# A change to a kernel

A Trainium2 kernel in raw Bass. Each change is traced through the code before it is run; then its result is given, and at the end why.

## The inputs

From the reference program:

~~~python
kernel_name = 'mk_metaformer_d1_conv_nchw256_r2_008c9d'
~~~

The reference program's inputs, by name, type and shape:

~~~text
x: float32 [4, 128, 32, 32]
L0_conv_qkv_cmp_w: float32 [128, 384]
L0_conv_qkv_cmp_b: float32 [384]
L0_conv_qkv_slc_w: float32 [128, 384]
L0_conv_qkv_slc_b: float32 [384]
L0_conv_cmpk_w1: float32 [2048, 256]
L0_conv_cmpk_b1: float32 [256]
L0_conv_cmpk_w2: float32 [256, 128]
L0_conv_cmpk_b2: float32 [128]
L0_conv_cmpv_w1: float32 [2048, 256]
L0_conv_cmpv_b1: float32 [256]
L0_conv_cmpv_w2: float32 [256, 128]
L0_conv_cmpv_b2: float32 [128]
L0_conv_pos_embed: float32 [1, 16, 128]
L0_conv_win_qkv_w: float32 [128, 384]
L0_conv_win_qkv_b: float32 [384]
L0_conv_win_proj_w: float32 [128, 128]
L0_conv_win_proj_b: float32 [128]
L0_conv_win_bias_table: float32 [169, 4]
L0_conv_proj_cmp_w: float32 [128, 128]
L0_conv_proj_cmp_b: float32 [128]
L0_conv_proj_slc_w: float32 [128, 128]
L0_conv_proj_slc_b: float32 [128]
L0_conv_gate_w1: float32 [128, 32]
L0_conv_gate_b1: float32 [32]
L0_conv_gate_w2: float32 [32, 3]
L0_conv_gate_b2: float32 [3]
L0_ffn_Wr: float32 [128, 8]
L0_ffn_br: float32 [8]
L0_ffn_ln_g: float32 [8, 128]
L0_ffn_ln_b: float32 [8, 128]
L0_ffn_W1: float32 [8, 128, 512]
L0_ffn_b1: float32 [8, 512]
L0_ffn_W2: float32 [8, 512, 128]
L0_ffn_b2: float32 [8, 128]
~~~

## The kernel

This version passes the check below. Parts that the changes do not touch are left out, as marked.

~~~python
import concourse.bass as bass
from concourse import mybir
from contextlib import ExitStack
F32 = mybir.dt.float32
U32 = mybir.dt.uint32
ALU = mybir.AluOpType
ACT = mybir.ActivationFunctionType
AX = mybir.AxisListType
B, C, H, W = 4, 128, 32, 32
N = H * W
NT = N // 128
HEADS, HD = 4, 32
SCALE = HD ** -0.5
KS = 4
NPOS = KS * KS
NBH = (H - KS) // 2 + 1
NB = NBH * NBH
M0, M1 = 128, NB - 128
NSEL = 16
NBLK = (H // KS) * (W // KS)
WS = 7
GRID = 5
WTOK = WS * WS
GH = C // 4
SIDE = 2 * WS - 1
NWIN = GRID * GRID
NPAIR = (NWIN + 1) // 2
NGRP = (NPAIR + 1) // 2
E, HF = 8, 512
HC = HF // 128
EPS_C, EPS_T = 1e-6, 1e-5
T_LAG = 2
NRING = T_LAG + 1
O_LAG = 6
PW_LAG, OW_LAG = 2, 3
SEL_STEP = NGRP - 1
WPARTS = [(0, 10), (10, 10), (20, 5)]
ROW = C + 2
CAP = B * N + 128
NTILE = 2 * B * N // 128 + E
AHEAD = 2
NTAB = NTILE + 4
NPAD = NTAB - 2 * B * N // 128
ZROWS = 2 * B * N + (E + NPAD) * 128
WPK = HF + HC * C + HC + 2
O_W2, O_B1, O_G, O_LB = HF, 2 * HF, 2 * HF + HC, 2 * HF + HC + 1
WX = WPK + C
TSTEP = 32
COLS = ["bq_c", "bk_c", "bv_c", "bq_s", "bk_s", "bv_s", "bq_w", "bk_w", "b1k0", "b1k1", "b1v0", "b1v1",
        "b2k", "gate_b1", "gate_b2", "br", "m0", "m1", "j", "j128"]
COL = {n: i for i, n in enumerate(COLS)}
COL_POS = len(COLS)
COL_DEST = COL_POS + NPOS
NCOL = COL_DEST + 2 * NT
ROW_BVW, ROW_B2V, ROW_PROJ, ROW_IOTA, ROW_BASE, ROW_STEP = 0, 128, 256, 640, 648, 656
NROW = ROW_STEP + TSTEP
def psum_plan():
    plan, uses, at = {}, [0] * 8, [0]
    def fill(*names, pair=False):
        if pair and at[0] % 2:
            at[0] += 1
        for name in names:
            bank = at[0] % 8
            plan[name] = (bank, uses[bank])
            uses[bank] += 1
            at[0] += 1
    fill("xt0", "xt1", "xh0", "xh1", "kc0", "kc1", "vc0", "vc1", "qc0", "qc1", "gh0", "gh1",
         "kw0", "kw1", "kw2", "qw0", "qw1", "qw2", "gz0", "gz1", "gt", "mk0", "mk1", "mv0", "mv1", "k2")
    fill(*(f"vw{g}" for g in range(NGRP)))
    fill("v2")
    for s in "cs":
# ... lines 72 to 97 left out
def pairs_of(g):
    return [p for p in (2 * g, 2 * g + 1) if p < NPAIR]
def pair_rows(p):
    return 64 * (len(windows_of(p)) - 1) + WTOK
def group_shape(g):
    return HEADS * len(pairs_of(g)), pair_rows(2 * g)
def windows_of(p):
    return [w for w in (2 * p, 2 * p + 1) if w < NWIN]
def build(nc, x, wqkv_c, wqkv_s, wqkv_w, w1k, w1v, w2k, w2v, gate_w1, gate_w2, projs, wr, fw1, fw2, fb1,
          fgb, fb2, bias_tab, cols_d, rows_d, ident_d, before_d, pad_d, xs_d, z_d, t_d, out):
    plan, uses = psum_plan()
    DVE_LINKS = 80
    with ExitStack() as ctx:
        def sb(name, shape, dt=F32):
            return ctx.enter_context(nc.sbuf_tensor(name, shape, dt))
        def sem(name):
            return ctx.enter_context(nc.semaphore(name))
# ... lines 115 to 124 left out
        wr_sb = sb("wr_sb", [128, E])
        fw_sb = sb("fw_sb", [128, E, WPK])
        before = sb("before", [128, 128])
        ones = sb("ones", [128, 128])
# ... lines 129 to 133 left out
        def col(name, p0=0, p1=128):
            return cols[p0:p1, COL[name]:COL[name] + 1]
# ... lines 136 to 163 left out
              for v in (r_P[:, 0:HEADS * 256], r_P[:, HEADS * 256:2 * HEADS * 256], r_gh[:, :])]
        t_tok = r_P[:, 0:N].rearrange("p (t c) -> p t c", t=NT)
        R = sb("R", [128, 2 * HEADS * N])
        PT = R[:, :].rearrange("p (a h n) -> p a h n", a=2, h=HEADS)
        at = [0]
        def part(n):
            at[0] += n
            return R[:, at[0] - n:at[0]]
        tw = part(3 * 392).rearrange("p (r n) -> p r n", r=3)
        ew = part(3 * 392).rearrange("p (r n) -> p r n", r=3)
        ptw = part(4 * 512).rearrange("p (r h n) -> p r h n", r=4, h=HEADS)
        xg = part(NSEL * NPOS).rearrange("p (k s) -> p k s", k=NSEL)
        kdup = part(2 * NSEL * NPOS).rearrange("p (k a s) -> p k a s", k=NSEL, a=2)
        kflip = part(2 * NSEL * NPOS).rearrange("p (k a s) -> p k a s", k=NSEL, a=2)
        khalf = part(NSEL * NPOS).rearrange("p (k s) -> p k s", k=NSEL)
        vselT = part(NSEL * NPOS)
        at[0] = 0
        gz = R[:, 0:N]
        at[0] = N
        pj = part(6 * C).rearrange("p (r n) -> p r n", r=2)
        xtT = part(N)
        pay = part(2 * NT * ROW).rearrange("p (k t c) -> p k t c", k=2, t=NT)
        xt_tok = r_xhat[:, :].rearrange("p (t c) -> p t c", t=NT)
        at[0] = 0
        wx = part(4 * WX).rearrange("p (r n) -> p r n", r=4)
        xrow = part(4 * ROW).rearrange("p (r n) -> p r n", r=4)
        wd = part(4 * 2).rearrange("p (r n) -> p r n", r=4)
        xe = part(2 * C).rearrange("p (r n) -> p r n", r=2)
        hT = part(2 * HF).rearrange("p (r c n) -> p r c n", r=2, c=HC)
        yb = part(C)
        yrow = part(4 * C).rearrange("p (r n) -> p r n", r=4)
        steps = part(E * TSTEP).rearrange("p (e s) -> p e s", e=E)
        cnt = part(E)
        ntl = part(E)
        upto = part(E)
        past = part(2 * E)[0:NTAB, :].rearrange("p (k e) -> p k e", k=2)
        tab = part(2)[0:NTAB, :]
        tabf = part(2)
        tab_i = part(2 * NTAB)[0:1, :].bitcast(U32).rearrange("p (k j) -> p k j", k=2)
        tailf = part(E)[0:1, :]
        tail_i = part(E)[0:1, :].bitcast(U32)
        t_all = w1k_sb[:, :, :].rearrange("p s n -> p (s n)")
        b2_all = w1v_sb[:, 0:4, :].rearrange("p s n -> p (s n)")
        zz = kbdw[:, :, :].rearrange("p h m -> p (h m)")[:, 0:4 * N].rearrange("p (r k n) -> p r k n", r=2, k=2)
        xo = w1v_sb[:, 4:12, :].rearrange("p s n -> p (s n)").rearrange("p (r n) -> p r n", r=2)
        stats = sb("stats", [128, NT, 6])
        mv = sb("mv", [128, NT, 2])
        rstd = sb("rstd", [128, NT])
        vpe = sb("vpe", [128, NT])
        gtok = sb("gtok", [128, NT, 3])
        ge = sb("ge", [128, NT, 3])
        nmx = sb("nmx", [128, NRING, HEADS])
        Z = sb("Z", [128, NRING, HEADS])
        rZ = sb("rZ", [128, NRING, HEADS])
        nmw = sb("nmw", [128, 3, 2 * HEADS])
        Zw = sb("Zw", [128, 3, 2 * HEADS])
# ... lines 220 to 240 left out
        ps = ctx.enter_context(nc.psum_tensor("ps", [128, 8 * 512], F32))
        bank_full = [sem(f"bank_full{i}") for i in range(8)]
        bank_read = [sem(f"bank_read{i}") for i in range(8)]
        const_in, proj_in, wk_in, wv_in = sem("const_in"), sem("proj_in"), sem("wk_in"), sem("wv_in")
        w2_in, win_in, tail_in, ffn_in = sem("w2_in"), sem("win_in"), sem("tail_in"), sem("ffn_in")
        bias_in = sem("bias_in")
        x_in, out_done = sem("x_in"), [sem(f"out_done{i}") for i in range(2)]
# ... lines 248 to 257 left out
        xt_ready, xn_ready = sem("xt_ready"), sem("xn_ready")
        ldif_ready, lexp_ready, picks_ready = sem("ldif_ready"), sem("lexp_ready"), sem("picks_ready")
        t_ready, t_stored = sem("t_ready"), sem("t_stored")
        pay_ready, pay2_ready, scattered = sem("pay_ready"), sem("pay2_ready"), sem("scattered")
        dve_done = sem("dve_done")
        cnt_full, cnt_ready, table_step = sem("cnt_full"), sem("cnt_ready"), sem("table_step")
        tail_ready, tab_ready, tab_full, table_in = sem("tail_ready"), sem("tab_ready"), sem("tab_full"), sem("table_in")
# ... lines 265 to 267 left out
        y_full, yb_ready, y_ready, wd_ready = sem("y_full"), sem("yb_ready"), sem("y_ready"), sem("wd_ready")
        y_out = [sem(f"y_out{i}") for i in range(4)]
        zz_in = [sem(f"zz_in{i}") for i in range(2)]
        sum_half, sum_ready, wx_ready, dest_ready, res_full, xo_ready, place_free = (
            sem(n) for n in ("sum_half", "sum_ready", "wx_ready", "dest_ready", "res_full", "xo_ready", "place_free"))
        def bank(name):
            k = plan[name][0]
            return ps[:, 512 * k:512 * k + 512]
        def free_for(b, name):
            k, n = plan[name]
            return bank_read[k], b * uses[k] + n + 1
        def filled(b, name):
            k, n = plan[name]
            return bank_full[k], b * uses[k] + n + 1
        def copied(b, name):
            k, n = plan[name]
            return bank_read[k], b * uses[k] + n + 2
        def full_sem(name):
            return bank_full[plan[name][0]]
        def read_sem(name):
            return bank_read[plan[name][0]]
        def window(w):
            r, c = divmod(w, GRID)
            return WS * r, min(WS, H - WS * r), WS * c, min(WS, W - WS * c)
        def keys_to_blocks(eng, ops, b, i):
# ... lines 293 to 296 left out
            for h in range(HEADS):
# ... lines 298 to 302 left out
                else:
                    last = ops.tensor_scalar(dst, src, col("bk_w", p0, p1), None, ALU.add)
            last.then_inc(read_sem(name), 1)
        def hid(r):
            return ps[:, 512 * (2 + r % 2):512 * (2 + r % 2) + 512]
        def turned(r):
            return ps[:, 512 * (r % 2):512 * (r % 2) + C]
        def outputs(r):
            return ps[:, 512 * (4 + r % 2):512 * (4 + r % 2) + C]
        block = ctx.enter_context(nc.Block())
        @block.sync
        def _(sp):
            sp.dma_start(x_sb[:, :], x[0, :, :]).then_inc(x_in, 16)
            sp.dma_start(ident[:, :], ident_d).then_inc(const_in, 16)
            sp.dma_start(cols[:, :], cols_d).then_inc(const_in, 16)
            sp.dma_start(rows[:, :], rows_d[0, :].partition_broadcast(128)).then_inc(const_in, 16)
            sp.dma_start(qkvc_sb[:, :], wqkv_c).then_inc(proj_in, 16)
            sp.dma_start(qkvw_sb[:, :], wqkv_w).then_inc(proj_in, 16)
            sp.wait_ge(zeroed, 5)
            for j in range(2):
                sp.dma_start(wbias[64 * j:64 * j + WTOK, :, :].rearrange("p h m -> p (h m)"), bias_tab).then_inc(bias_in, 16)
            sp.dma_start(w1k_sb[:, :, :], w1k.rearrange("(c s) n -> c s n", s=NPOS)).then_inc(wk_in, 16)
            sp.dma_start(w1v_sb[:, :, :], w1v.rearrange("(c s) n -> c s n", s=NPOS)).then_inc(wv_in, 16)
            sp.dma_start(w2k_sb[:, :, :], w2k.rearrange("(a p) n -> p a n", p=128)).then_inc(w2_in, 16)
            sp.dma_start(w2v_sb[:, :, :], w2v.rearrange("(a p) n -> p a n", p=128)).then_inc(w2_in, 16)
            sp.dma_start(qkvs_sb[:, :], wqkv_s).then_inc(tail_in, 16)
            sp.dma_start(proj_sb[:, :, :], projs.rearrange("a p n -> p a n")).then_inc(tail_in, 16)
            sp.dma_start(wr_sb[:, :], wr).then_inc(tail_in, 16)
            sp.dma_start(before[:, :], before_d).then_inc(tail_in, 16)
            sp.dma_start(fw_sb[:, :, 0:HF], fw1.rearrange("e p n -> p e n")).then_inc(ffn_in, 16)
            for c in range(HC):
                sp.dma_start(fw_sb[:, :, O_W2 + C * c:O_W2 + C * c + C],
                             fw2[:, C * c:C * c + C, :].rearrange("e p n -> p e n")).then_inc(ffn_in, 16)
            sp.dma_start(fw_sb[:, :, O_B1:O_B1 + HC], fb1).then_inc(ffn_in, 16)
            sp.dma_start(fw_sb[:, :, O_G:O_G + 2], fgb).then_inc(ffn_in, 16)
            sp.dma_start(xs_d[E * CAP:E * CAP + NPAD * 128, :], pad_d[E * 128:(E + NPAD) * 128, :]).then_inc(pad_in, 16)
            def select_tokens(b):
                sp.wait_ge(xblk_ready, b + 1)
                sp.wait_ge(sel_ready, b + 1)
                sp.nop(nofuse=True)
                for i in range(NSEL):
                    idx = sp.value_load(topc[0:1, i:i + 1], min_val=0, max_val=NBLK - 1)
                    sp.dma_start(xg[:, i, :], xblk[:, bass.ds(idx, 1), :].rearrange("p a s -> p (a s)")).then_inc(xg_in, 16)
            def store_t(b):
                sp.wait_ge(t_ready, b + 1)
                sp.dma_start(t_d[bass.ds(b, 1), :, :].rearrange("a p n -> (a p) n") if not isinstance(b, int) else t_d[b, :, :],
                             r_P[:, 0:N]).then_inc(t_stored, 16)
            with sp.Fori(1, B) as b:
                sp.wait_ge(*filled(b - 1, "xt1"))
                sp.dma_start(x_sb[:, :], x[bass.ds(b, 1), :, :].rearrange("a p n -> (a p) n")).then_inc(x_in, 16)
                select_tokens(b - 1)
                store_t(b - 1)
            select_tokens(B - 1)
            sp.wait_ge(*copied(B - 1, "mv1"))
            sp.dma_start(b2_all, fb2[0, :].partition_broadcast(128)).then_inc(table_in, 16)
            store_t(B - 1)
            sp.wait_ge(t_stored, 16 * B)
            sp.dma_start(t_all.rearrange("p (b n) -> p b n", b=B), t_d.rearrange("b p n -> p b n")).then_inc(t_in, 16)
            sp.wait_ge(tail_ready, 1)
            for e in range(E):
                row = sp.value_load(tail_i[0:1, e:e + 1], min_val=0, max_val=E * CAP - 128)
                sp.dma_start(xs_d[bass.ds(row, 128), :], pad_d[128 * e:128 * e + 128, :]).then_inc(pad_in, 16)
            sp.wait_ge(pad_in, 16 * (E + 1))
            sp.wait_ge(scattered, 16 * 2 * NT * B)
            sp.wait_ge(tab_ready, 2)
            def load_rows(i, k):
                row = sp.value_load(tab_i[0:1, 1, bass.ds(4 * i + k, 1)],
                                    min_val=0, max_val=E * CAP + (NPAD - 1) * 128)
                sp.dma_start(xrow[:, k, :], xs_d[bass.ds(row, 128), :]).then_inc(xrow_in[k], 16)
            for k in range(4):
                load_rows(0, k)
# ... lines 374 to 391 left out
        def _(pool):
# ... lines 393 to 404 left out
            def inverse_root(b, k):
                pool.wait_ge(var_ready, b * 3 + k + 1)
                gp.tensor_tensor(rstd[:, :], vpe[:, :], minus_half[:, :], ALU.pow).then_inc(rstd_ready, 1)
# ... lines 408 to 425 left out
            def windows(b):
                for g in range(NGRP + 1):
# ... lines 428 to 433 left out
                    if g >= 1:
# ... lines 435 to 438 left out
                        gp.tensor_tensor(v, v, rZw[0:np_, k, 0:n].unsqueeze(2).to_broadcast([np_, n, WTOK]),
                                         ALU.mult).then_inc(wprob_ready, 1)
                inverse_root(b, 1)
                inverse_root(b, 2)
            def scatter_rows(b):
                for k in range(2):
                    pool.wait_ge(pay2_ready if k else pay_ready, b + 1)
                    pool.nop(nofuse=True)
                    for t in range(NT):
                        gp.indirect_dma_start(xs_d, bass.IndirectOffsetOnAxis(pos[:, NT * k + t:NT * k + t + 1], 0),
                                              pay[:, k, t, :], None).then_inc(scattered, 16)
            head(0)
            with pool.Fori(0, B - 1) as b:
# ... lines 452 to 460 left out
            def weight_and_place(i, n):
                k, turn = n % 4, i + n // 4
                pool.wait_ge(xrow_in[k], 16 * turn + 16)
                if not isinstance(turn, int) or turn > 0:
                    pool.wait_ge(y_out[k], 16 * turn)
                pool.nop(nofuse=True)
                gp.tensor_copy(wd[:, k, :], xrow[:, k, C:C + 2]).then_inc(wd_ready, 1)
            def outputs_out(i):
                for r in range(4):
                    weight_and_place(i, r + 1)
                    pool.wait_ge(wd_ready, 4 * i + r + 1)
                    pool.wait_ge(y_ready, 4 * i + r + 3)
                    pool.nop(nofuse=True)
                    gp.indirect_dma_start(z_d, bass.IndirectOffsetOnAxis(wd[:, r, 1:2].bitcast(U32), 0),
                                          yrow[:, r, :], None).then_inc(y_out[r], 16)
            weight_and_place(0, 0)
            outputs_out(0)
# ... lines 478 to 480 left out
        def _(act):
            sc = nc.scalar
            with act.Fori(0, B) as b:
                act.wait_ge(const_in, 48)
                for i in range(2):
                    act.wait_ge(*filled(b, f"xt{i}"))
                    sc.activation(x_tok[:, 4 * i:4 * i + 4, :].rearrange("p t c -> p (t c)"), bank(f"xt{i}"),
                                  ACT.Copy).then_inc(read_sem(f"xt{i}"), 1)
                for i in range(2):
                    act.wait_ge(*filled(b, f"xh{i}"))
                    sc.activation(xhatT[:, 16 * i:16 * i + 16, :].rearrange("p r c -> p (r c)"), bank(f"xh{i}"),
                                  ACT.Copy).then_inc(read_sem(f"xh{i}"), 1)
                for i in range(2):
                    act.wait_ge(*filled(b, f"kc{i}"))
                    sc.activation(kcT[:, 16 * i:16 * i + 16, :].rearrange("p r c -> p (r c)"), bank(f"kc{i}"),
                                  ACT.Identity, bias=col("bk_c")).then_inc(read_sem(f"kc{i}"), 1)
                for i in range(2):
                    act.wait_ge(*filled(b, f"gh{i}"))
                    sc.activation(gh[:, 512 * i:512 * i + 512], bank(f"gh{i}"), ACT.Gelu,
                                  bias=col("gate_b1")).then_inc(read_sem(f"gh{i}"), 1)
                keys_to_blocks(act, sc, b, 1)
                for i in (0, 2):
                    w0, nw = WPARTS[i]
                    act.wait_ge(*filled(b, f"qw{i}"))
                    sc.activation(qwT[:, w0 * WTOK:(w0 + nw) * WTOK], bank(f"qw{i}")[:, 0:nw * WTOK],
                                  ACT.Identity, bias=col("bq_w")).then_inc(read_sem(f"qw{i}"), 1)
                for i in range(2):
                    act.wait_ge(*filled(b, f"gz{i}"))
                    sc.activation(gz[0:3, 512 * i:512 * i + 512], bank(f"gz{i}")[0:3, :], ACT.Identity,
                                  bias=col("gate_b2", 0, 3)).then_inc(read_sem(f"gz{i}"), 1)
                act.wait_ge(*filled(b, "gt"))
                sc.activation(ge[:, :, :].rearrange("p t g -> p (t g)"), bank("gt")[:, 0:3 * NT], ACT.Exp,
                              scale=-1.0).then_inc(read_sem("gt"), 1)
                for name, h, bias in (("mk", hk, "b1k"), ("mv", hv, "b1v")):
                    for a in range(2):
                        act.wait_ge(*filled(b, f"{name}{a}"))
                        sc.activation(h[:, a, :], bank(f"{name}{a}")[:, 0:NB], ACT.Gelu,
                                      bias=col(f"{bias}{a}")).then_inc(read_sem(f"{name}{a}"), 1)
                act.wait_ge(*filled(b, "k2"))
                for h in range(HEADS):
                    q = slice(HD * h, HD * h + HD)
                    last = sc.activation(kbd[q, h, 0:NB], bank("k2")[q, 0:NB], ACT.Identity,
                                         bias=col("b2k", HD * h, HD * h + HD))
                last.then_inc(read_sem("k2"), 1)
                def exps(s, base, t, m):
                    act.wait_ge(max_ready, b * 2 * NT + base + t + 1)
                    for h in range(HEADS):
                        name = f"S{s}{t}{'ab'[h // 2]}"
                        last = sc.activation(Pb[t % NRING][:, h, 0:m], bank(name)[:, (h % 2) * m:(h % 2) * m + m], ACT.Exp,
                                             bias=nmx[:, t % NRING, h:h + 1], accum_out=Z[:, t % NRING, h:h + 1])
                        if h % 2:
                            last.then_inc(read_sem(name), 1)
                def second_chunk(s, t, m1):
                    name = f"T{s}{t}b"
                    act.wait_ge(*filled(b, name))
                    dst = PT[0:m1, 1, :, 128 * t:128 * t + 128]
                    src = bank(name)[0:m1, :].rearrange("p (h n) -> p h n", h=HEADS)
                    if s == "c":
                        sc.activation(dst, src, ACT.Copy, accum_out=impacc[0:m1, 1, t:t + 1]).then_inc(read_sem(name), 1)
                    else:
                        sc.activation(dst, src, ACT.Copy).then_inc(read_sem(name), 1)
                act.wait_ge(place_free, b + 1)
                for t in range(NT + T_LAG):
                    if t < NT:
# ... lines 545 to 547 left out
                for g in range(NGRP + OW_LAG):
                    if g < NGRP:
                        n, np_ = group_shape(g)
                        act.wait_ge(wsub_ready, b * NGRP + g + 1)
                        sc.activation(ew[0:np_, g % 3, 0:n * WTOK], tw[0:np_, g % 3, 0:n * WTOK], ACT.Exp)\
                          .then_inc(wexp_ready, 1)
                    if 0 <= g - PW_LAG < NGRP:
                        for p in pairs_of(g - PW_LAG):
                            np_ = pair_rows(p)
                            act.wait_ge(*filled(b, f"PW{p}"))
                            sc.activation(ptw[0:WTOK, p % 4, :, 0:np_],
                                          bank(f"PW{p}")[0:WTOK, :].rearrange("p (h n) -> p h n", h=HEADS)[:, :, 0:np_],
                                          ACT.Copy).then_inc(read_sem(f"PW{p}"), 1)
                act.wait_ge(*filled(b, "vt"))
                sc.activation(v_sb[:, :, :].rearrange("p a c -> p (a c)"), bank("vt")[:, 0:2 * C],
                              ACT.Copy).then_inc(read_sem("vt"), 1)
                for t in range(NT + T_LAG):
                    if t < NT:
                        exps("s", NT, t, 256)
                    if t >= T_LAG:
                        second_chunk("s", t - T_LAG, 128)
                for i in range(2):
                    act.wait_ge(*filled(b, f"tt{i}"))
                    sc.activation(xtT[:, 512 * i:512 * i + 512], bank(f"tt{i}"), ACT.Copy)\
                      .then_inc(read_sem(f"tt{i}"), 1)
                for i in range(2):
                    act.wait_ge(*filled(b, f"rl{i}"))
                    sc.activation(gz[0:E, 512 * i:512 * i + 512], bank(f"rl{i}")[0:E, :], ACT.Identity,
                                  bias=col("br", 0, E)).then_inc(read_sem(f"rl{i}"), 1)
                act.wait_ge(ldif_ready, b + 1)
                sc.activation(ldif[:, 1, :], ldif[:, 0, :], ACT.Exp).then_inc(lexp_ready, 1)
                act.wait_ge(xn_ready, 2 * b + 2)
                sc.activation(pay[:, 1, :, 0:C], pay[:, 0, :, 0:C], ACT.Copy).then_inc(pay2_ready, 1)
            def hidden(r, n):
                act.wait_ge(h_full, n)
                for c in range(HC):
                    last = sc.activation(hT[:, r % 2, c, :], hid(r)[:, C * c:C * c + C], ACT.Gelu,
                                         bias=wx[:, r, O_B1 + c:O_B1 + c + 1])
                last.then_inc(h_ready, 1)
            hidden(0, 1)
            with act.Fori(0, NTILE // 4) as i:
                for r in range(4):
                    hidden((r + 1) % 4, 4 * i + r + 2)
            for b in range(B):
                k = b % 2
                if b >= 2:
                    act.wait_ge(out_done[k], 16 * (b // 2))
                for j in range(2):
                    act.wait_ge(res_full, 2 * b + j + 1)
                    sc.activation(xo[:, k, 512 * j:512 * j + 512], ps[:, 512 * (2 * b + j):512 * (2 * b + j) + 512], ACT.Copy)\
                      .then_inc(xo_ready, 1)
                act.wait_ge(xo_ready, 2 * b + 2)
                act.dma_start(out[b, :, :], xo[:, k, :]).then_inc(out_done[k], 16)
        @block.vector
        def _(dve):
            ve = nc.vector
            for k in range(8):
                ve.memset(ps[:, 512 * k:512 * k + 512], 0.0).then_inc(bank_read[k], 1)
            for t in (NT, 0):
                ve.memset(cum[:, t, :], 0.0).then_inc(y_ready, 1)
            dve.wait_ge(y_ready, 2)
            dve.wait_ge(const_in, 48)
            ve.tensor_copy(dest[:, :], cols[:, COL_DEST:COL_DEST + 2 * NT]).then_inc(dest_ready, 1)
            with dve.Fori(0, B) as b:
                links = [0]
                def link(ins):
                    links[0] += 1
                    ins.then_inc(dve_done, 1)
                    dve.wait_ge(dve_done, b * DVE_LINKS + links[0])
                def normalise(k, src, dst, eps, ready):
# ... lines 618 to 625 left out
                    link(last)
                    ve.tensor_scalar(vpe[:, :], mv[:, :, 1], eps, None, ALU.add).then_inc(var_ready, 1)
                    dve.wait_ge(rstd_ready, b * 3 + k + 1)
                    for t in range(NT):
                        last = ve.tensor_scalar(dst[:, t, :], src[:, t, :], mv[:, t, 0:1], rstd[:, t:t + 1],
                                                ALU.subtract, ALU.mult)
                        if t % 4 == 3:
                            last.then_inc(ready, 1)
# ... lines 634 to 639 left out
                for s in range(NPOS):
                    r, c = divmod(s, KS)
                    ve.tensor_scalar(kp[:, s, :].rearrange("p (r c) -> p r c", r=NBH),
                                     kcT[:, r:r + 2 * NBH - 1:2, c:c + 2 * NBH - 1:2],
                                     cols[:, COL_POS + s:COL_POS + s + 1], None, ALU.add).then_inc(kp_ready, 1)
                for i in range(2):
                    dve.wait_ge(*filled(b, f"vc{i}"))
                    ve.tensor_scalar(vcT[:, 16 * i:16 * i + 16, :].rearrange("p r c -> p (r c)"), bank(f"vc{i}"),
                                     col("bv_c"), None, ALU.add).then_inc(read_sem(f"vc{i}"), 1)
                def queries(name, bias):
                    for i in range(2):
                        dve.wait_ge(*filled(b, f"{name}{i}"))
                        ve.tensor_scalar(qT[:, 512 * i:512 * i + 512], bank(f"{name}{i}"), col(bias), SCALE,
                                         ALU.add, ALU.mult).then_inc(read_sem(f"{name}{i}"), 1)
                queries("qc", "bq_c")
                keys_to_blocks(dve, ve, b, 0)
# ... lines 656 to 658 left out
                ve.tensor_scalar(qwT[:, w0 * WTOK:(w0 + nw) * WTOK], bank("qw1")[:, 0:nw * WTOK],
                                 col("bq_w"), None, ALU.add).then_inc(read_sem("qw1"), 1)
                dve.wait_ge(*copied(b, "gt"))
                link(ve.tensor_scalar(ge[:, :, :], ge[:, :, :], 1.0, None, ALU.add))
# ... lines 663 to 674 left out
                def maxima(s, t, m):
                    dve.wait_ge(*filled(b, f"S{s}{t}a"))
                    dve.wait_ge(*filled(b, f"S{s}{t}b"))
                    k = plan[f"S{s}{t}a"][0]
                    v = ps[:, 512 * k:512 * k + 1024].rearrange("p (a n) -> p a n", a=2)[:, :, 0:2 * m]
                    ve.tensor_reduce(nmx[:, t % NRING, :].rearrange("p (a h) -> p a h", a=2),
                                     v.rearrange("p a (h m) -> p a h m", h=2), AX.X, ALU.max, negate=True)\
                      .then_inc(max_ready, 1)
                def divide(s, t, m):
                    dve.wait_ge(*copied(b, f"S{s}{t}b"))
                    link(ve.reciprocal(rZ[:, t % NRING, :], Z[:, t % NRING, :]))
                    for h in range(HEADS):
                        v = Pb[t % NRING][:, h, 0:m]
                        last = ve.tensor_scalar(v, v, rZ[:, t % NRING, h:h + 1],
                                                None, ALU.mult)
                    last.then_inc(prob_ready, 1)
                def first_chunk(s, t):
                    name = f"T{s}{t}a"
                    dve.wait_ge(*filled(b, name))
                    dst = PT[:, 0, :, 128 * t:128 * t + 128]
                    src = bank(name).rearrange("p (h n) -> p h n", h=HEADS)
                    if s == "c":
                        ve.tensor_scalar(dst, src, 1.0, None, ALU.mult, ALU.add,
                                         accum_out=impacc[:, 0, t:t + 1]).then_inc(read_sem(name), 1)
                    else:
                        ve.tensor_copy(dst, src).then_inc(read_sem(name), 1)
                def branch_output(s, i, dst):
                    dve.wait_ge(*filled(b, f"O{s}{i}"))
                    ve.tensor_copy(dst[:, 512 * i:512 * i + 512], bank(f"O{s}{i}")).then_inc(read_sem(f"O{s}{i}"), 1)
                def tiles(s, m, dst):
                    for t in range(NT + T_LAG):
                        if t < NT:
                            maxima(s, t, m)
                        if 1 <= t <= NT:
                            divide(s, t - 1, m)
                        if t >= T_LAG:
                            first_chunk(s, t - T_LAG)
                        if t == O_LAG + 1:
                            branch_output(s, 0, dst)
# ... lines 714 to 721 left out
                def top_blocks():
# ... lines 723 to 733 left out
                    link(ve.max_index(topi[0:1, 8:16], top[0:1, 8:16], imprun[0:1, 1, :]))
                    ve.tensor_scalar(topc[0:1, :], topi[0:1, :], float(NBLK - 1), None, ALU.min).then_inc(sel_ready, 1)
                def flip(name, bias):
                    dve.wait_ge(*filled(b, name))
                    ve.tensor_scalar(kdup[:, :, :, :],
                                     bank(name)[:, 0:NSEL * NPOS].rearrange("p (k s) -> p k s", s=NPOS)
                                     .unsqueeze(2).to_broadcast([128, NSEL, 2, NPOS]),
                                     col(bias), None, ALU.add).then_inc(read_sem(name), 1)
                    dve.wait_ge(*copied(b, name))
                    link(ve.transpose(kflip[:, :, :, :].rearrange("p k a s -> p (k a s)"),
                                      kdup[:, :, :, :].rearrange("p k a s -> p (k a s)")))
                    link(ve.tensor_scalar(khalf[:, :, :], kflip[:, :, 0, :], col("m0"), None, ALU.mult))
                def selected_keys():
                    flip("ks", "bk_s")
                    for h in range(HEADS):
                        p0, p1 = HD * h, HD * h + HD
                        last = ve.scalar_tensor_tensor(
                            out=kbd[p0:p1, h, :].rearrange("p (k i) -> p k i", i=NPOS), in0=kflip[p0:p1, :, 1, :],
                            scalar=col("m1", p0, p1), in1=khalf[p0:p1, :, :], op0=ALU.mult, op1=ALU.add)
                    last.then_inc(kbd_sel_ready, 1)
                    dve.wait_ge(kbd_sel_ready, b + 1)
                def selected_values():
                    flip("vs", "bv_s")
                    ve.scalar_tensor_tensor(
                        out=vselT[:, :].rearrange("p (k i) -> p k i", i=NPOS), in0=kflip[:, :, 1, :],
                        scalar=col("m1"), in1=khalf[:, :, :], op0=ALU.mult, op1=ALU.add).then_inc(vselT_ready, 1)
                dve.wait_ge(bias_in, 32)
                for g in range(NGRP + OW_LAG):
                    if g < NGRP:
# ... lines 763 to 765 left out
                        if n > HEADS:
                            ve.scalar_tensor_tensor(
# ... lines 768 to 770 left out
                                .to_broadcast([np_, 2, HEADS * WTOK]),
                                op0=ALU.mult, op1=ALU.add).then_inc(read_sem(f"SW{g}"), 1)
                        else:
                            ve.scalar_tensor_tensor(
                                out=tw[0:np_, k, 0:m], in0=bank(f"SW{g}")[0:np_, 0:m], scalar=SCALE,
                                in1=wbias[0:np_, :, :].rearrange("p h m -> p (h m)"),
                                op0=ALU.mult, op1=ALU.add).then_inc(read_sem(f"SW{g}"), 1)
                        dve.wait_ge(*copied(b, f"SW{g}"))
                        ve.tensor_reduce(nmw[0:np_, k, 0:n], tw[0:np_, k, 0:m].rearrange("p (a m) -> p a m", m=WTOK),
# ... lines 780 to 837 left out
                dve.wait_ge(lexp_ready, b + 1)
                link(ve.tensor_scalar(ldif[:, 2, :], ldif[:, 1, :], 1.0, None, ALU.add))
                link(ve.reciprocal(wtop[:, 0, :], ldif[:, 2, :]))
                for t in range(NT):
                    link(ve.tensor_tensor(cum[:, t + 1, :], cum[:, t, :], picks[:, t, :], ALU.add))
                link(ve.tensor_tensor(wtop[:, 1, :], wtop[:, 0, :], ldif[:, 1, :], ALU.mult))
                ve.tensor_copy(pay[:, :, :, C], wtop[:, :, :]).then_inc(picks_ready, 1)
                dve.wait_ge(dest_ready, b + 1)
                ve.tensor_copy(pay[:, :, :, C + 1].bitcast(U32), dest[:, :].rearrange("p (k t) -> p k t", k=2))
                ve.tensor_scalar(dest[:, :], dest[:, :], float(N), None, ALU.add).then_inc(dest_ready, 1)
                dve.wait_ge(*filled(b, "rk"))
                ve.tensor_tensor(rkb[:, :, :], bank("rk")[:, 0:NT * E].rearrange("p (t e) -> p t e", e=E),
# ... lines 850 to 853 left out
                for i in range(2):
                    last = ve.tensor_tensor(oneh[:, i, :, :], oneh[:, i, :, :], rkb[:, :, :], ALU.mult)
                link(last)
                link(ve.tensor_reduce(posf[:, :, :], oneh[:, :, :, :], AX.X, ALU.add))
# ... lines 858 to 860 left out
            def step(ins):
                done[0] += 1
                ins.then_inc(table_step, 1)
                dve.wait_ge(table_step, done[0])
            dve.wait_ge(cnt_full, 1)
            step(ve.tensor_copy(cnt[:, :], ps[:, 512 * 6:512 * 6 + E]))
            step(ve.tensor_tensor(tailf[:, :], cnt[0:1, :], rows[0:1, ROW_BASE:ROW_BASE + E], ALU.add))
            ve.tensor_copy(tail_i[:, :], tailf[:, :]).then_inc(tail_ready, 1)
            step(ve.tensor_tensor(steps, cnt[:, :].unsqueeze(2).to_broadcast([128, E, TSTEP]),
                                  rows[:, ROW_STEP:ROW_STEP + TSTEP].unsqueeze(1).to_broadcast([128, E, TSTEP]), ALU.is_gt))
            step(ve.tensor_reduce(ntl[:, :], steps, AX.X, ALU.add))
            step(ve.tensor_copy(upto[:, 0:1], ntl[:, 0:1]))
            for e in range(1, E):
                step(ve.tensor_tensor(upto[:, e:e + 1], upto[:, e - 1:e], ntl[:, e:e + 1], ALU.add))
            step(ve.tensor_scalar(past[:, 0, :], upto[0:NTAB, :], col("j", 0, NTAB), None, ALU.is_le))
            step(ve.tensor_scalar(past[:, 1, :], ntl[0:NTAB, :], -128.0, float(CAP), ALU.mult, ALU.add))
            step(ve.tensor_tensor(past[:, 1, :], past[:, 1, :], past[:, 0, :], ALU.mult))
            step(ve.tensor_reduce(tabf[0:NTAB, :], past[:, :, :], AX.X, ALU.add))
            ve.tensor_scalar(tab[:, 0:1], tabf[0:NTAB, 0:1], float(E - 1), None, ALU.min)
            ve.tensor_tensor(tab[:, 1:2], tabf[0:NTAB, 1:2], col("j128", 0, NTAB), ALU.add).then_inc(tab_ready, 1)
            dve.wait_ge(tab_full, 1)
            ve.tensor_copy(tab_i[:, :, :], ps[0:1, 512 * 7:512 * 7 + 2 * 128].rearrange("p (k j) -> p k j", k=2)[:, :, 0:NTAB])\
              .then_inc(tab_ready, 1)
            dve.wait_ge(tab_ready, 2)
            def expert_input(i, n):
                r = n % 4
                e = dve.value_load(tab_i[0:1, 0, bass.ds(4 * i + n, 1)], min_val=0, max_val=E - 1)
                ve.tensor_copy(wx[:, r, 0:WPK], fw_sb[:, bass.ds(e, 1), :].rearrange("p a n -> p (a n)"))
                ve.tensor_copy(wx[:, r, WPK:WX], b2_all[:, bass.ds(e * C, C)]).then_inc(wx_ready, 1)
                dve.wait_ge(tr_full, 4 * i + n + 1)
                dve.wait_ge(wx_ready, 4 * i + n + 1)
                ve.tensor_scalar(xe[:, r % 2, :], turned(r), wx[:, r, O_G:O_G + 1], wx[:, r, O_LB:O_LB + 1],
                                 ALU.mult, ALU.add).then_inc(xe_ready, 1)
            def tiles4(i):
                for r in range(4):
                    expert_input(i, r + AHEAD)
                    dve.wait_ge(y_full, 4 * i + r + 1)
                    ve.tensor_tensor(yb, outputs(r), wx[:, r, WPK:WX], ALU.add).then_inc(yb_ready, 1)
                    dve.wait_ge(wd_ready, 4 * i + r + 1)
                    if not isinstance(i, int):
                        dve.wait_ge(y_out[r], 16 * i)
                    dve.wait_ge(yb_ready, 4 * i + r + 1)
                    ve.tensor_scalar(yrow[:, r, :], yb, wd[:, r, 0:1], None, ALU.mult).then_inc(y_ready, 1)
            dve.wait_ge(ffn_in, 16 * (HC + 3))
            dve.wait_ge(table_in, 16)
            for n in range(AHEAD):
                expert_input(0, n)
            tiles4(0)
            with dve.Fori(1, NTILE // 4) as i:
                tiles4(i)
            dve.wait_ge(t_in, 16)
            for b in range(B):
                k = b % 2
                dve.wait_ge(zz_in[k], 32 * (b // 2) + 32)
                ve.tensor_tensor(zz[:, k, 0, :], zz[:, k, 0, :], zz[:, k, 1, :], ALU.add).then_inc(sum_half, 1)
                dve.wait_ge(sum_half, b + 1)
                ve.tensor_tensor(zz[:, k, 0, :], zz[:, k, 0, :], t_all[:, N * b:N * b + N], ALU.add).then_inc(sum_ready, 1)
        @block.tensor
        def _(pe):
            mm, tr = nc.tensor.matmul, nc.tensor.transpose
            with pe.Fori(0, B) as b:
                def transposes(name, srcs, k, m):
                    pe.wait_ge(*free_for(b, name))
                    for j, src in enumerate(srcs):
                        last = tr(bank(name)[0:m, k * j:k * j + k], src, ident[0:k, 0:k])
                    last.then_inc(full_sem(name), 1)
                pe.wait_ge(const_in, 48)
                pe.wait_ge(x_in, b * 16 + 16)
# ... lines 929 to 934 left out
                def project(name, weights, rhs, n, m=128):
                    pe.wait_ge(*free_for(b, name))
                    dst = bank(name)[0:m, 0:n]
                    mm(dst, weights, rhs, start=True, stop=True).then_inc(full_sem(name), 1)
                def pixels(i):
                    return xhatT[:, 16 * i:16 * i + 16, :]
# ... lines 941 to 1006 left out
                def branch_output(s, i, chunks):
                    for k in "ab":
                        pe.wait_ge(*copied(b, f"T{s}{4 * i + 3}{k}"))
                    name = f"O{s}{i}"
                    pe.wait_ge(*free_for(b, name))
                    for a, m in enumerate(chunks):
                        for h in range(HEADS):
                            last = mm(bank(name)[HD * h:HD * h + HD, :], v_sb[0:m, a, HD * h:HD * h + HD],
                                      PT[0:m, a, h, 512 * i:512 * i + 512], start=(a == 0), stop=(a == 1))
                    last.then_inc(full_sem(name), 1)
# ... lines 1017 to 1102 left out
                for t in range(NT):
                    name = f"pj{t}"
                    pe.wait_ge(*free_for(b, name))
                    for i, src in enumerate((ocT[:, 128 * t:128 * t + 128], osT[:, 128 * t:128 * t + 128],
                                             owT[:, 128 * t:128 * t + 128])):
                        last = mm(bank(name)[:, C * i:C * i + C], src, proj_sb[:, i, :], start=True, stop=True)
                    last.then_inc(full_sem(name), 1)
                for i in range(2):
# ... lines 1111 to 1123 left out
                pe.wait_ge(*free_for(b, "rk"))
                mm(bank("rk")[:, 0:NT * E], before[:, :], picks[:, :, :], start=True, stop=False)
                mm(bank("rk")[:, 0:NT * E], ones[:, :], cum[:, 0:NT, :], start=False, stop=True)\
                    .then_inc(full_sem("rk"), 1)
            for k in range(8):
                pe.wait_ge(bank_read[k], B * uses[k] + 1)
            mm(ps[:, 512 * 6:512 * 6 + E], ones[:, :], cum[:, NT, :], start=True, stop=True).then_inc(cnt_full, 1)
            pe.wait_ge(tab_ready, 1)
            for k in range(2):
                last = mm(ps[0:1, 512 * 7 + 128 * k:512 * 7 + 128 * k + NTAB], tab[:, k:k + 1], ident[0:NTAB, 0:NTAB],
                          start=True, stop=True)
            last.then_inc(tab_full, 1)
            def turn_rows(r, loaded):
                pe.wait_ge(xrow_in[r], loaded)
                tr(turned(r), xrow[:, r, 0:C], ident[:, :]).then_inc(tr_full, 1)
            def first_layer(r, n):
                pe.wait_ge(xe_ready, n)
                for c in range(HC):
                    last = mm(hid(r)[:, C * c:C * c + C], wx[:, r, C * c:C * c + C], xe[:, r % 2, :], start=True, stop=True)
                last.then_inc(h_full, 1)
            turn_rows(0, 16)
            turn_rows(1, 16)
            first_layer(0, 1)
            with pe.Fori(0, NTILE // 4) as i:
                for r in range(4):
                    turn_rows((r + AHEAD) % 4, 16 * i + 16 * ((r + AHEAD) // 4) + 16)
                    first_layer((r + 1) % 4, 4 * i + r + 2)
                    pe.wait_ge(h_ready, 4 * i + r + 1)
                    pe.wait_ge(y_ready, 4 * i + r + 1)
                    for c in range(HC):
                        last = mm(outputs(r), hT[:, r % 2, c, :], wx[:, r, O_W2 + C * c:O_W2 + C * c + C],
                                  start=(c == 0), stop=(c == HC - 1))
                    last.then_inc(y_full, 1)
            pe.wait_ge(y_ready, NTILE + 2)
            pe.wait_ge(h_ready, NTILE + 1)
            pe.wait_ge(xe_ready, NTILE + AHEAD)
            for b in range(B):
                pe.wait_ge(sum_ready, b + 1)
                for j in range(2):
                    for q in range(4):
                        last = tr(ps[:, 512 * (2 * b + j) + 128 * q:512 * (2 * b + j) + 128 * q + 128],
                                  zz[:, b % 2, 0, 128 * (4 * j + q):128 * (4 * j + q) + 128], ident[:, :])
                    last.then_inc(res_full, 1)
def kernel(**inputs):
    import numpy as np
    import concourse.bacc as bacc
    from concourse.bass_utils import run_bass_kernel_spmd
    p = {k.replace("L0_conv_", "").replace("L0_ffn_", "f_"): np.asarray(v) for k, v in inputs.items()}
    cols = np.zeros((128, NCOL), np.float32)
    def put(name, v):
        v = v.reshape(-1)
        cols[:v.size, COL[name]] = v
    L = C // NPOS
    ws = p["qkv_slc_w"].reshape(C, 3, NPOS, L)
    wqkv_s = np.concatenate([ws[:, 0].reshape(C, C), ws[:, 1].transpose(0, 2, 1).reshape(C, C),
# ... lines 1179 to 1201 left out
    cols[:, COL_POS:COL_POS + NPOS] = p["pos_embed"].reshape(C, NPOS)
    cols[:, COL_DEST:] = (np.arange(128)[:, None, None] * NT + np.arange(NT) + np.array([0, B * N])[:, None]).reshape(128, -1)
    rows = np.zeros((1, NROW), np.float32)
    rows[0, ROW_BVW:ROW_BVW + C] = p["win_qkv_b"][2 * C:]
# ... lines 1206 to 1209 left out
    rows[0, ROW_STEP:] = 128 * np.arange(TSTEP)
    pad = np.zeros(((E + NPAD) * 128, ROW), np.float32)
    pad[:, C + 1] = (2 * B * N + np.arange((E + NPAD) * 128, dtype=np.int32)).view(np.float32)
    flipped = p["win_bias_table"].reshape(SIDE, SIDE, HEADS)[::-1, ::-1].transpose(2, 0, 1)
# ... lines 1214 to 1229 left out
    aps = {k: nc.dram_tensor(k, v.shape, F32, kind="ExternalInput").ap() for k, v in arrays.items()}
    out = nc.dram_tensor("out", (B, C, N), F32, kind="ExternalOutput").ap()
    for name, shape in (("xs_d", (E * CAP + NPAD * 128, ROW)), ("z_d", (ZROWS, C)), ("t_d", (B, 128, N))):
        aps[name] = nc.dram_tensor(name, shape, F32, kind="Internal").ap()
# ... lines 1234 to 1237 left out
~~~

## The check

Each version is built for the chip and then run in the instruction-level simulator with its race detector on. The run must end, and the outputs must be finite and agree with the reference within bounds. A version can fail by a data race, a semaphore race, a deadlock, NaN or inf, wrong values, a read of memory that it has not written, or a refusal by the build. The simulator fills memory that was never written with NaN and refuses most reads of bytes that still belong to an earlier tile.

## Change 1, to the kernel above

~~~diff
--- before.py
+++ after.py
@@ -42,9 +42,9 @@
 NTAB = NTILE + 4
 NPAD = NTAB - 2 * B * N // 128
 ZROWS = 2 * B * N + (E + NPAD) * 128
-WPK = HF + HC * C + HC + 2
-O_W2, O_B1, O_G, O_LB = HF, 2 * HF, 2 * HF + HC, 2 * HF + HC + 1
-WX = WPK + C
+O_B1, O_G, O_LB = HF, HF + HC, HF + HC + 1
+W1X = HF + HC + 2
+WPK = W1X + HC * C
 TSTEP = 32
 COLS = ["bq_c", "bk_c", "bv_c", "bq_s", "bk_s", "bv_s", "bq_w", "bk_w", "b1k0", "b1k1", "b1v0", "b1v1",
         "b2k", "gate_b1", "gate_b2", "br", "m0", "m1", "j", "j128"]
@@ -185,13 +185,14 @@
         pay = part(2 * NT * ROW).rearrange("p (k t c) -> p k t c", k=2, t=NT)
         xt_tok = r_xhat[:, :].rearrange("p (t c) -> p t c", t=NT)
         at[0] = 0
-        wx = part(4 * WX).rearrange("p (r n) -> p r n", r=4)
+        wx = part(4 * W1X).rearrange("p (r n) -> p r n", r=4)
         xrow = part(4 * ROW).rearrange("p (r n) -> p r n", r=4)
         wd = part(4 * 2).rearrange("p (r n) -> p r n", r=4)
         xe = part(2 * C).rearrange("p (r n) -> p r n", r=2)
         hT = part(2 * HF).rearrange("p (r c n) -> p r c n", r=2, c=HC)
-        yb = part(C)
+        yb = part(2 * C).rearrange("p (r n) -> p r n", r=2)
         yrow = part(4 * C).rearrange("p (r n) -> p r n", r=4)
+        at[0] = 2 * N + 6 * C + 2 * NT * ROW
         steps = part(E * TSTEP).rearrange("p (e s) -> p e s", e=E)
         cnt = part(E)
         ntl = part(E)
@@ -331,7 +332,7 @@
             sp.dma_start(before[:, :], before_d).then_inc(tail_in, 16)
             sp.dma_start(fw_sb[:, :, 0:HF], fw1.rearrange("e p n -> p e n")).then_inc(ffn_in, 16)
             for c in range(HC):
-                sp.dma_start(fw_sb[:, :, O_W2 + C * c:O_W2 + C * c + C],
+                sp.dma_start(fw_sb[:, :, W1X + C * c:W1X + C * c + C],
                              fw2[:, C * c:C * c + C, :].rearrange("e p n -> p e n")).then_inc(ffn_in, 16)
             sp.dma_start(fw_sb[:, :, O_B1:O_B1 + HC], fb1).then_inc(ffn_in, 16)
             sp.dma_start(fw_sb[:, :, O_G:O_G + 2], fgb).then_inc(ffn_in, 16)
@@ -578,15 +579,24 @@
                 sc.activation(ldif[:, 1, :], ldif[:, 0, :], ACT.Exp).then_inc(lexp_ready, 1)
                 act.wait_ge(xn_ready, 2 * b + 2)
                 sc.activation(pay[:, 1, :, 0:C], pay[:, 0, :, 0:C], ACT.Copy).then_inc(pay2_ready, 1)
+            def expert_weights(i, n):
+                e = act.value_load(tab_i[0:1, 0, bass.ds(4 * i + n, 1)], min_val=0, max_val=E - 1)
+                sc.activation(wx[:, n % 4, :], fw_sb[:, bass.ds(e, 1), 0:W1X].rearrange("p a n -> p (a n)"), ACT.Copy)\
+                  .then_inc(wx_ready, 1)
             def hidden(r, n):
                 act.wait_ge(h_full, n)
                 for c in range(HC):
                     last = sc.activation(hT[:, r % 2, c, :], hid(r)[:, C * c:C * c + C], ACT.Gelu,
                                          bias=wx[:, r, O_B1 + c:O_B1 + c + 1])
                 last.then_inc(h_ready, 1)
+            act.wait_ge(ffn_in, 16 * (HC + 3))
+            act.wait_ge(tab_ready, 2)
+            for n in range(AHEAD):
+                expert_weights(0, n)
             hidden(0, 1)
             with act.Fori(0, NTILE // 4) as i:
                 for r in range(4):
+                    expert_weights(i, r + AHEAD)
                     hidden((r + 1) % 4, 4 * i + r + 2)
             for b in range(B):
                 k = b % 2
@@ -884,24 +894,21 @@
             dve.wait_ge(tab_ready, 2)
             def expert_input(i, n):
                 r = n % 4
-                e = dve.value_load(tab_i[0:1, 0, bass.ds(4 * i + n, 1)], min_val=0, max_val=E - 1)
-                ve.tensor_copy(wx[:, r, 0:WPK], fw_sb[:, bass.ds(e, 1), :].rearrange("p a n -> p (a n)"))
-                ve.tensor_copy(wx[:, r, WPK:WX], b2_all[:, bass.ds(e * C, C)]).then_inc(wx_ready, 1)
+                dve.wait_ge(wx_ready, 4 * i + n + 1)
                 dve.wait_ge(tr_full, 4 * i + n + 1)
-                dve.wait_ge(wx_ready, 4 * i + n + 1)
                 ve.tensor_scalar(xe[:, r % 2, :], turned(r), wx[:, r, O_G:O_G + 1], wx[:, r, O_LB:O_LB + 1],
                                  ALU.mult, ALU.add).then_inc(xe_ready, 1)
             def tiles4(i):
                 for r in range(4):
                     expert_input(i, r + AHEAD)
+                    e = dve.value_load(tab_i[0:1, 0, bass.ds(4 * i + r, 1)], min_val=0, max_val=E - 1)
                     dve.wait_ge(y_full, 4 * i + r + 1)
-                    ve.tensor_tensor(yb, outputs(r), wx[:, r, WPK:WX], ALU.add).then_inc(yb_ready, 1)
+                    ve.tensor_tensor(yb[:, r % 2, :], outputs(r), b2_all[:, bass.ds(e * C, C)], ALU.add).then_inc(yb_ready, 1)
                     dve.wait_ge(wd_ready, 4 * i + r + 1)
                     if not isinstance(i, int):
                         dve.wait_ge(y_out[r], 16 * i)
                     dve.wait_ge(yb_ready, 4 * i + r + 1)
-                    ve.tensor_scalar(yrow[:, r, :], yb, wd[:, r, 0:1], None, ALU.mult).then_inc(y_ready, 1)
-            dve.wait_ge(ffn_in, 16 * (HC + 3))
+                    ve.tensor_scalar(yrow[:, r, :], yb[:, r % 2, :], wd[:, r, 0:1], None, ALU.mult).then_inc(y_ready, 1)
             dve.wait_ge(table_in, 16)
             for n in range(AHEAD):
                 expert_input(0, n)
@@ -1148,10 +1155,12 @@
                 for r in range(4):
                     turn_rows((r + AHEAD) % 4, 16 * i + 16 * ((r + AHEAD) // 4) + 16)
                     first_layer((r + 1) % 4, 4 * i + r + 2)
+                    e = pe.value_load(tab_i[0:1, 0, bass.ds(4 * i + r, 1)], min_val=0, max_val=E - 1)
                     pe.wait_ge(h_ready, 4 * i + r + 1)
                     pe.wait_ge(y_ready, 4 * i + r + 1)
                     for c in range(HC):
-                        last = mm(outputs(r), hT[:, r % 2, c, :], wx[:, r, O_W2 + C * c:O_W2 + C * c + C],
+                        last = mm(outputs(r), hT[:, r % 2, c, :],
+                                  fw_sb[:, bass.ds(e, 1), W1X + C * c:W1X + C * c + C].rearrange("p a n -> p (a n)"),
                                   start=(c == 0), stop=(c == HC - 1))
                     last.then_inc(y_full, 1)
             pe.wait_ge(y_ready, NTILE + 2)
~~~

### Trace

1. Hunks in order.
   - Constants: W1X = 512+4+2 = 518, and WPK = 518+512 = 1030 with w2 moved to the end. WX is gone.
   - Layout of R: `wx` shrinks to 4*518, `yb` becomes two slots, and `at[0]` is reset before `steps`.
   - SP: the w2 load targets column W1X.
   - ACT: `expert_weights` is added, with `value_load`, a copy into `wx`, `wx_ready`, and waits on `ffn_in` and `tab_ready`.
   - DVE: the copies and the `ffn_in` wait are removed, and b2 is read straight from `b2_all`.
   - PE: a `value_load` is added, and w2 is read from `fw_sb` through a register.

2. Packing. Per expert: w1 0..512, b1 512..516, g/lb 516..518, w2 518..1030. The loads use 0:HF, O_B1 = 512, O_G = 516 and W1X+128c, the last ending at 1030. The width of `fw_sb` is 1030 before and after. Every column is written under its new name. The printed lines show no leftover use of O_W2 or WX.

3. Map of R (8192 columns). New:
   - wx 0..2072, xrow 2072..2592, wd 2592..2600, xe 2600..2856
   - hT 2856..3880, yb 3880..4136, yrow 4136..4648
   - The reset is 2048+768+2080 = 4896, so steps 4896..5152, cnt, ntl and upto to 5176, past to 5192, tab 5194, tabf 5196, tab_i 5348, tailf 5356, tail_i 5364.

   Old tenants: gz 0..1024, pj 1024..1792, xtT 1792..2816, pay 2816..4896. Nothing in the table overlaps the expert buffers or pay.

4. Can the table buffers, now at 4896, hit something alive? Earlier tenants there are PT, kdup, kflip, khalf and vselT. The first DVE write of the table follows `dve.wait_ge(cnt_full, 1)`. PE raises that after `pe.wait_ge(bank_read[k], B * uses[k] + 1)` for all eight banks and after all its own matmuls, which the Trainium skill's TensorE page says complete in program order. The scatters may still be reading pay, which ends exactly at 4896. The reset keeps the table clear of it.

5. Can expert buffers overwrite pay during the scatters?
   - `wx` ends at 2072, below pay.
   - `xrow` lies under xtT, and SP also waits on `scattered` before `load_rows`.
   - xe slot 1 (2728..2856) touches pay, but DVE writes it after `tr_full`, which needs `xrow_in`, which follows the `scattered` wait.
   - hT, yb and yrow come later on that same chain.
   - wd follows `xrow_in`.

   ACT writes `wx` after `tab_ready` 2, and that is after `cnt_full`, so gz, pj and xtT have no PE reader left.

6. wx ring: ACT writes tile t into slot t%4, last used by t-4. In ACT's trip T, `expert_weights` for T+2 follows `hidden` for T, which waited for h_full T+1. First trip: T=0 writes slot 2, unused. T=2 (tile 4, slot 0): h_full 3 means first_layer(2) ran, which PE issues in trip 1 after trip 0 waited h_ready 1. So DVE's reads for tile 0, PE's w1 reads and ACT's own bias reads of slot 0 are all finished. Last: T=71 writes tile 73; index 68+3+2 = 73 is below NTAB = 76, and the value is clamped to E-1.

7. Semaphore wx_ready: only ACT increments it now, once per tile, total 74. DVE waits 4i+n+1, at most 74. DVE's reads of g and lb follow that wait. ACT's bias read is ordered behind its own write through wx_ready, xe_ready and h_full. No printed increment of it remains on DVE.

8. Does the cycle close into a deadlock? ACT writes wx 0 and 1 without a PE dependency, DVE makes xe 0 and 1, PE makes first_layer(0), and `hidden(0, 1)` proceeds. Trip T: ACT writes wx T+2 before waiting h_full T+2, which needs xe T+1. DVE's wait wx_ready T+3 is met once hidden(T) is done, and hidden(T) needs xe T. PE's h_ready T+1 is hidden(T). In the last trip PE's first_layer of tile 72 waits xe_ready 73, and h_ready ends at 73 = NTILE+1 as PE expects. No wait circles back.

9. The removed `ffn_in` wait on DVE: DVE no longer reads fw_sb. Its increments are 1+4+1+1 = 7, so 112, which ACT waits for in full. PE's w2 reads follow first_layer, hence xe_ready, hence wx_ready, hence that wait. The first_layer matmuls precede the w2 matmul on PE.

10. PE's `value_load` of tab_i: is it ordered after DVE's write? The only direct PE wait is `tab_ready` 1, before the table is transposed. In trip 0 the load follows first_layer(0,1) and first_layer(1,2), whose `pe.wait_ge(xe_ready, n)` implies DVE passed `tab_ready` 2. As separate wait instructions these hold the sequencer. If the builder attached such a wait to the following matmul, the sequencer could run ahead of queued matmuls and read tab_i early. The printed code does not show that, though `nop(nofuse=True)` elsewhere shows that some fusing exists. This place stays the least certain one. The index 4i+r reaches 71, in range.

11. Operands. The PE moving operand is fp32, 128 columns, in SBUF, with a register start at a multiple of 4 bytes. The static hT is the stationary operand. ACT copies SBUF to SBUF at a register offset, as DVE did before. The DVE add takes one PSUM input and one SBUF input from partition 0. `b2_all` holds 1024 columns, and e*C+C reaches 1024 with e at most 7. It is loaded under `table_in`, which DVE still waits for, and no later printed write touches w1v_sb slots 0..3.

12. yb with two slots: slot T%2 is rewritten at T+2 after y_full T+3. PE raised that after y_ready T+3, and the two initial memsets count, so yrow(T) is complete. The outputs banks 4 and 5 obey the same wait. The xe ring is unchanged: xe T+2 waits tr_full T+3, which PE issues after first_layer(T).

13. Values: tile T uses expert tab_i[0,T] in the ACT copy, in the PE w2 read and in the DVE b2 read, all with matching indices. The algebra is the same as before.

14. Weighing: layout, ring reuse, counts and values all close. The riskiest new access is PE's register load of tab_i, ordered through `pe.wait_ge(xe_ready, n)` in first_layer. If anything fails, a race on that read is the first candidate. The forecast is a pass.

Verdict before the run: it passes the check (chance of passing: 70 in 100).

### Result

The version passed the check.

## Why change 1 passed

A near version failed with a data race:

~~~text
RaceCondition: Single-core race (core 0)
WRITE(R) without proper synchronization with prior op WRITE(R) which is Activation instruction #528, but this WRITE is only synchronized with Activation instructions through #527.
Prior Instruction I-1658 : ACT Activation wait:S[xn_ready]>=R[Activation_tmp_1655] out=[dt.float32@R_set+3856:[[8192, 128], [130, 8], [1, 128]]] in=[dt.float32@R_set+2816:[[8192, 128], [130, 8], [1, 128]], 0, 1, 0] func=ActivationFunctionType.Copy  update:S[pay2_ready]++1
Current Instruction I-2792 : DVE TensorCopy wait:S[cnt_full]>=1 out=[dt.float32@R_set+4776:[[8192, 128], [1, 8]]] in=[dt.float32@ps_set+3072:[[4096, 128], [1, 8]]]  update:S[table_step]++1
~~~

From that version to this one:

~~~diff
--- before.py
+++ after.py
@@ -191,6 +191,7 @@
         xe = part(2 * C).rearrange("p (r n) -> p r n", r=2)
         hT = part(2 * HF).rearrange("p (r c n) -> p r c n", r=2, c=HC)
-        yb = part(C)
+        yb = part(2 * C).rearrange("p (r n) -> p r n", r=2)
         yrow = part(4 * C).rearrange("p (r n) -> p r n", r=4)
+        at[0] = 2 * N + 6 * C + 2 * NT * ROW
         steps = part(E * TSTEP).rearrange("p (e s) -> p e s", e=E)
         cnt = part(E)
@@ -903,10 +904,10 @@
                     e = dve.value_load(tab_i[0:1, 0, bass.ds(4 * i + r, 1)], min_val=0, max_val=E - 1)
                     dve.wait_ge(y_full, 4 * i + r + 1)
-                    ve.tensor_tensor(yb, outputs(r), b2_all[:, bass.ds(e * C, C)], ALU.add).then_inc(yb_ready, 1)
+                    ve.tensor_tensor(yb[:, r % 2, :], outputs(r), b2_all[:, bass.ds(e * C, C)], ALU.add).then_inc(yb_ready, 1)
                     dve.wait_ge(wd_ready, 4 * i + r + 1)
                     if not isinstance(i, int):
                         dve.wait_ge(y_out[r], 16 * i)
                     dve.wait_ge(yb_ready, 4 * i + r + 1)
-                    ve.tensor_scalar(yrow[:, r, :], yb, wd[:, r, 0:1], None, ALU.mult).then_inc(y_ready, 1)
+                    ve.tensor_scalar(yrow[:, r, :], yb[:, r % 2, :], wd[:, r, 0:1], None, ALU.mult).then_inc(y_ready, 1)
             dve.wait_ge(table_in, 16)
             for n in range(AHEAD):
~~~

The riskiest choice is where the count and table buffers sit in R. DVE starts writing them after `dve.wait_ge(cnt_full, 1)`. That wait does not cover ACT's last copy into `pay[:, 1, :, 0:C]`: the copy increments `pay2_ready`, whose printed waiter is Pool's `scatter_rows`. SP's wait on `scattered` protects the row loads and what follows from them, not the count and table writes.

`pay` occupies columns 2816 to 4896. The line `at[0] = 2 * N + 6 * C + 2 * NT * ROW` equals 4896, so `steps` starts exactly where `pay` ends, and `cnt` is 5152 to 5160.

The near version lacked that line. Its buffers ran on from 2072: `yb` ended at 4008, `yrow` at 4520, `steps` at 4776, so `cnt` was 4776 to 4784. The message prints `R_set+4776` for the DVE write. The ACT copy starts at 3856 with eight runs of 128 at step 130, the last covering 4766 to 4894, so the bytes overlap. The message states the rule: the DVE write was synchronized with ACT only through #527, and the copy is #528.

In the kernel before the change, size did the protecting: four `wx` slots of 1158 columns put `steps` at 7080. The expert buffers that still lie over `pay` are written only down the chain from `sp.wait_ge(scattered, 16 * 2 * NT * B)`.

On a chip. No chip run of this version is shown, and a pass in the simulator leaves that open.

The trace in hindsight. The forecast was right. Steps 3 to 5 decided it: step 3's offsets recount correctly, step 4 credits the reset, and step 5 ties the remaining overlaps to `scattered`.

Step 4 is false in one detail: it lists "khalf and vselT" as earlier tenants at 4896. `khalf` is 5680 to 5936 and `vselT` 5936 to 6192, beyond the table's end at 5364; only PT, `kdup` and `kflip` reach there. Step 4 also names the scatters' reads of `pay`, while the near run raced on ACT's write to it; the same line clears both.

Step 10's doubt about PE's `value_load` is settled for the simulator only. Step 8's "without a PE dependency" is too wide: ACT's `tab_ready` 2 wait needs PE's `tab_full`, which PE raises before the loop, so no cycle follows. Step 12's two-slot `yb` argument recounts correctly; the near version had one slot, but its message reports only the `cnt` write, so whether one slot would race is not shown.

To carry over. When shrinking one buffer in a hand-packed region moves later buffers down, recompute their offsets against earlier tenants of the region, and check that the first write's wait covers each engine's last access, including a copy whose semaphore goes only to another engine.
